# A change to a kernel

A Trainium2 kernel in raw Bass for eight cores. Each change is traced through the code before it is run; then its result is given, and at the end why.

## The inputs

From the reference program:

~~~python
kernel_name = 'mk_recurrent_d2_jaxref_1024_00ef1f'
~~~

The reference program's inputs, by name, type and shape, before any split over the cores:

~~~text
L0_attn_x: float32 [8, 2048, 1024]
L0_attn_W_in: float32 [1024, 2080]
L0_attn_w_conv: float32 [4, 1, 2080]
L0_attn_b_conv: float32 [2080]
L0_attn_theta: float32 [1, 1, 32, 32, 4]
L0_attn_decay_slopes: float32 [28]
L0_attn_anchor_slopes: float32 [4]
L0_attn_score_scale: float32 [32]
L0_attn_deriv_logits: float32 [3]
L0_attn_norm_scale: float32 [256]
L0_attn_W_re: float32 [128, 32]
L0_attn_W_im: float32 [128, 32]
L0_attn_W_out: float32 [1024, 1024]
L0_ffn_weight: float32 [1024, 1024]
L0_ffn_bias: float32 [1024]
L0_ffn_delta_w: float32 [1024, 32]
L0_ffn_delta_act: float32 [1]
L1_attn_Wqkv: float32 [3072, 1024]
L1_attn_bqkv: float32 [3072]
L1_attn_Wqa: float32 [1024, 1024]
L1_attn_bqa: float32 [1024]
L1_attn_Wka: float32 [1024, 1024]
L1_attn_bka: float32 [1024]
L1_attn_Wd: float32 [1024, 1024]
L1_attn_bd: float32 [1024]
L1_ffn_gate_w: float32 [8, 1024]
L1_ffn_wg: float32 [8, 1024, 256]
L1_ffn_wu: float32 [8, 1024, 256]
L1_ffn_wd: float32 [8, 256, 1024]
~~~

## The kernel

This version passes the check below. Parts that the changes do not touch are left out, as marked.

~~~python
import numpy as np
import ml_dtypes
import concourse.bass as bass
import concourse.mybir as mybir
from concourse.bass_utils import run_bass_kernel_spmd
F32 = mybir.dt.float32
BF16 = mybir.dt.bfloat16
U32 = mybir.dt.uint32
U16 = mybir.dt.uint16
AF = mybir.ActivationFunctionType
ALU = mybir.AluOpType
AX = mybir.AxisListType
BF16NP = ml_dtypes.bfloat16
T = 2048
D = 1024
NT = T // 128
ND = D // 128
MAGIC = float(np.float32(1.5 * 2 ** 23))
LN2 = float(np.log(2.0))
TWO_PI = float(2 * np.pi)
XW = ND * T + 128
ENGINES = ("sync", "tensor", "vector", "scalar", "gpsimd")
OWN = {"tensor": "te", "vector": "dve", "scalar": "act", "gpsimd": "gp"}
class KB:
    def __init__(self):
        self.nc = bass.Bass("TRN2", target_bir_lowering=False)
        self.H = {}
        self.q = {e: [] for e in ENGINES}
        self.counts = {}
        self.sb = {}
        self._ctx = []
        self.semnames = []
        self.passed = {e: {} for e in ENGINES}
        self.slots = []
    def din(self, name, shape, dt=F32):
        self.H[name] = self.nc.dram_tensor(name, list(shape), dt,
                                           kind="ExternalInput").ap()
        return self.H[name]
    def dout(self, name, shape, dt=F32):
        self.H[name] = self.nc.dram_tensor(name, list(shape), dt,
                                           kind="ExternalOutput").ap()
        return self.H[name]
    def dtmp(self, name, shape, dt=F32):
        self.H[name] = self.nc.dram_tensor(name, list(shape), dt,
                                           kind="Internal").ap()
        return self.H[name]
    def S(self, name, shape, dtype):
        cm = self.nc.sbuf_tensor(name, list(shape), dtype)
        h = cm.__enter__()
        self._ctx.append(cm)
        self.sb[name] = h
        return h
    def PSUM(self, name, shape=(128, 512), dtype=F32):
        cm = self.nc.psum_tensor(name, list(shape), dtype)
        h = cm.__enter__()
        self._ctx.append(cm)
        return h
    def sem(self, *names):
        self.semnames.extend(names)
    def marker(self):
        return len(self._ctx)
    def free_to(self, mark):
        while len(self._ctx) > mark:
            cm = self._ctx.pop()
            cm.__exit__(None, None, None)
    def do(self, eng, f):
        return (OWN[eng], self.op(eng, f, OWN[eng]))
    def need(self, eng, *toks):
        for t in toks:
            if t is not None and self.passed[eng].get(t[0], 0) < t[1]:
                self.passed[eng][t[0]] = t[1]
                self.wait(eng, t[0], t[1])
    def dma(self, eng, slot, f):
        if slot not in self.slots:
            self.slots.append(slot)
            self.sem(slot)
        if self.cnt(slot):
            self.need(eng, (slot, self.cnt(slot)))
        self.counts[slot] = self.cnt(slot) + 16
        self.q[eng].append(
            lambda E, _f=f, _s=slot: _f(E[eng]).then_inc(E["S"][_s], 16))
        return (slot, self.counts[slot])
    def barrier(self, name="ph", but=()):
        but = [t[0] for t in but]
        for s in ["te", "act", "dve", "gp"] + self.slots:
            if self.cnt(s) and s not in but:
                self.need("sync", (s, self.cnt(s)))
        v = self.op("sync", lambda e: e.nop(), name)
        for eng in ("tensor", "vector", "scalar", "gpsimd"):
            self.wait(eng, name, v)
        return v
    def op(self, eng, f, inc=None, n=1):
        if inc is None:
            self.q[eng].append(lambda E, _f=f: _f(E[eng]))
            return None
        self.counts[inc] = self.counts.get(inc, 0) + n
        v = self.counts[inc]
        self.q[eng].append(
            lambda E, _f=f, _s=inc, _n=n: _f(E[eng]).then_inc(E["S"][_s], _n))
        return v
    def cnt(self, sem):
        return self.counts.get(sem, 0)
    def wait(self, eng, sem, val):
        assert val <= self.cnt(sem), (sem, val, self.cnt(sem))
        self.q[eng].append(
            lambda E, _s=sem, _v=val: E[eng].wait_ge(E["S"][_s], _v))
    def finalize(self):
        nc = self.nc
        semctx = []
        S = {}
        for n in self.semnames:
            cm = nc.semaphore(n)
# ... lines 113 to 116 left out
        E = {"S": S}
        def runner(engname):
            def _run(eng):
                E[engname] = eng
                for f in self.q[engname]:
                    f(E)
            return _run
# ... lines 124 to 160 left out
def host_l0_inputs(inputs):
# ... lines 162 to 170 left out
    h["l0_wconv_sr"] = np.ascontiguousarray(np.tile(wc[:, 2048:2080].T, (4, 1)))
    h["l0_bconv_r"] = np.ascontiguousarray(
        inputs["L0_attn_b_conv"][:2048].reshape(16, 128).T)
    h["l0_bconv_sr"] = np.ascontiguousarray(np.tile(
        inputs["L0_attn_b_conv"][2048:2080].reshape(32, 1), (4, 1)))
    h["l0_slopes"] = np.ascontiguousarray(np.tile(np.concatenate(
        [inputs["L0_attn_decay_slopes"], inputs["L0_attn_anchor_slopes"]]
    ).reshape(32, 1), (4, 1)))
    h["l0_score"] = np.ascontiguousarray(np.tile(
# ... lines 180 to 219 left out
    kb = KB()
# ... lines 221 to 235 left out
    kb.PSALL = kb.PSUM("PS", (128, 4096))
# ... lines 237 to 256 left out
    kb.barrier(but=kb.t_pw + kb.t_d2)
# ... lines 258 to 260 left out
    do, need = kb.do, kb.need
# ... lines 262 to 277 left out
def emit_l0_ffn(kb):
    H, sb, do, need, dma = kb.H, kb.sb, kb.do, kb.need, kb.dma
    PS = kb.PSALL
    xn_fm, g0 = sb["xn_fm"], sb["g0"]
    NP = NT // 2
# ... lines 283 to 311 left out
    wv = H["L0_ffn_weight"].rearrange("(k n p) d -> k p n d", p=128, n=2)
    xv = H["x0"].rearrange("(k n p) d -> k p n d", p=128, n=2)
    def load_pair(n, after=None):
        src = wv[n] if n < 4 else xv[n - 4]
        need("sync", after)
        return dma("sync", f"s_xt{n % 3}", lambda e, _n=n, _s=src: e.dma_start(
            out=xt[_n % 3][:].rearrange("p (n d) -> p n d", n=2), in_=_s))
# ... lines 319 to 338 left out
    kb.t_wz = {n: emit_wz_load(kb, n, None) for n in range(3)}
# ... lines 340 to 353 left out
    t_sp = do("scalar", lambda e: e.activation(svec[:, 7:8], svec[:, 7:8], AF.Ln,
                                               bias=1.0, scale=1.0))
    def quant(src, out, n, f_s, wide, after, early=None, late=None):
        amax, scl, rs = qs[:, 0:64], qs[:, 64:128], qs[:, 128:192]
        s3 = src.rearrange("p (b k) -> p b k", k=32)
        a = qa[:, 0:2 * D]
        a3 = a.rearrange("p (b k) -> p b k", k=32)
# ... lines 361 to 424 left out
    def stats(p):
        n, L = p + 4, lst[:, p * 16:(p + 1) * 16]
        need("scalar", t_xt[n], t_init)
        for j in range(2):
            for k, fn in enumerate((AF.Identity, AF.Square)):
                need("scalar", t_junk[0])
                t = t_junk[0] = do("scalar", lambda e, _j=j, _k=k, _f=fn: e.activation(
                    junk[:], xt[n % 3][:, _j * D:(_j + 1) * D], _f, bias=0.0,
                    scale=1.0, accum_out=L[:, 2 * _k + _j:2 * _k + _j + 1]))
        t_raw[p] = t
    def moments(p):
        L = lst[:, p * 16:(p + 1) * 16]
# ... lines 437 to 454 left out
    def shift(p):
        L = lst[:, p * 16:(p + 1) * 16]
        need("vector", t_raw[p])
        t_stat[p] = do("vector", lambda e: e.tensor_tensor(
            L[:, 12:14], L[:, 4:6], L[:, 10:12], ALU.mult))
# ... lines 460 to 473 left out
        kb.t_xt_last = t_f
# ... lines 475 to 483 left out
    def first_norm():
        shift(0)
        normalize(0)
        moments(1)
# ... lines 488 to 630 left out
    WT = 512
# ... lines 632 to 689 left out
    def rows(name, dst, r0, src, after):
        need("sync", after)
        return [dma("sync", f"s_{name}{j}", lambda e, _j=j: e.dma_start(
            out=dst[r0:r0 + 32, _j * WT:(_j + 1) * WT],
            in_=src[_j * 32:(_j + 1) * 32, :])) for j in range(4)]
    kb.t_pw = rows("pw", sb["pw_bf"], 0, pw_r, t_w)
    kb.t_d2 = rows("dh", sb["d2"], 0, dh, t) + rows("dl", sb["d2"], 32, dl, t_d)
def emit_wz_load(kb, n, after):
    it, kind = n // 2, n % 2
    fc = it % 8 + 8 * kind
    kb.need("gpsimd", after)
    return kb.dma("gpsimd", f"s_wz{n % 3}", lambda e: e.dma_start(
        out=kb.sb[f"wz{n % 3}"][:], in_=kb.H["l0_wz"][fc]))
def emit_l0_attn(kb):
    H, sb, do, need, dma = kb.H, kb.sb, kb.do, kb.need, kb.dma
    PS = kb.PSALL
# ... lines 706 to 708 left out
    W = 1024
    two = range(2)
# ... lines 711 to 732 left out
    PY, PM = PS[:, 2048:3072], PS[:, 3072:4096]
    t_wz, t_wout = kb.t_wz, None
    ring = {"n": 0, "free": [None, None]}
    def pair():
        k = ring["n"] % 2
        ring["n"] += 1
        need("tensor", ring["free"][k])
        return k, PS[:, k * 1024:(k + 1) * 1024]
    NI = 16
# ... lines 742 to 831 left out
    def turn_1(s):
        it, m = divmod(s, 4)
        c, b = it % 8, it % 2
        th = thd[:, c * 4 + m:c * 4 + m + 1]
        need("scalar", t_xv[it], t_abs.get(s - 2))
        t_u[s] = do("scalar", lambda e: e.activation(
            frac[s % 2][:], xv[b][:], AF.Identity, bias=sb["magic"][:, 0:1],
            scale=th))
    def turn_2(s):
        need("vector", t_u[s])
        return do("vector", lambda e: e.tensor_scalar(
            out=frac[s % 2][:], in0=frac[s % 2][:], scalar1=MAGIC, scalar2=None,
            op0=ALU.subtract))
    def turn_3(s, t):
        it, m = divmod(s, 4)
        c, b = it % 8, it % 2
        th = thd[:, c * 4 + m:c * 4 + m + 1]
        need("vector", t)
        t_frac[s] = do("vector", lambda e: e.scalar_tensor_tensor(
            out=frac[s % 2][:], in0=xv[b][:], scalar=th, in1=frac[s % 2][:],
            op0=ALU.mult, op1=ALU.subtract))
        if m == 3:
            t_xvfree[b] = t_frac[s]
    def sincos(s):
        k = s % 2
        need("scalar", t_frac[s], t_mul.get(s - 2), t_afrfree[0])
        t_sin[s] = do("scalar", lambda e: e.activation(
            sn[k][:], frac[k][:], AF.Sin, bias=0.0, scale=TWO_PI))
        t_abs[s] = do("scalar", lambda e: e.activation(
            afr[:], frac[k][:], AF.Abs, bias=0.0, scale=1.0))
        need("scalar", t_abs[s])
        t_afrfree[0] = t_cos[s] = do("scalar", lambda e: e.activation(
            cn[k][:], afr[:], AF.Sin, bias=sb["halfpi"][:, 0:1], scale=-TWO_PI))
    def values(s, r):
        it = s // 4
        need("vector", t_cos[s], t_pp[it], t_vrfree[r])
        src = cn if r == 0 else sn
        t_mul[s] = do("vector", lambda e: e.tensor_tensor(
            vr[r][:], pp[it % 2][:], src[s % 2][:], ALU.mult))
        return t_mul[s]
# ... lines 872 to 886 left out
    def squares(s):
        k = s % 2
        need("scalar", t_scan[s], t_pe.get(s - 2))
        for r in two:
            t_sq[s] = do("scalar", lambda e, _r=r: e.activation(
                sq[_r][k][:], cs[_r][k][:], AF.Square, bias=0.0, scale=1.0))
# ... lines 893 to 926 left out
    def scale_of(it):
        need("scalar", t_msq[it], t_grfree[0], t_afrfree[0])
        t = do("scalar", lambda e: e.activation(afr[:], PM, AF.Ln, bias=0.0,
                                                scale=1.0 / 256.0))
        t_mfree[0] = t
        need("scalar", t)
        t_afrfree[0] = t_rn[it] = do("scalar", lambda e: e.activation(
            rn[:], afr[:], AF.Exp, bias=0.0, scale=-0.5))
# ... lines 935 to 950 left out
    def y_of(h, c):
        if h == 0:
            return yh[:, c * W:(c + 1) * W]
        if c < 2:
            return yhx[:, c * W:(c + 1) * W]
        return g0[:, (c - 2) * D:(c - 1) * D]
    def bufs(i):
        k = max(i - 7, 0) % 3
        return (*sums_x[k], k, i - 1 if i <= 7 else i - 3 if k == 0 or i > 9 else None)
    def load_x(i):
        _, x, k, last = bufs(i)
        if k:
            need("sync", t_frac[63], t_u[63], t_abs[63])
        need("sync", t_add.get(last))
        t_x[i] = dma("sync", f"s_xr{k}", lambda e: e.dma_start(out=x[:], in_=xr[i]))
# ... lines 966 to 979 left out
        if last is not None and last in t_store:
# ... lines 981 to 991 left out
    def sums(i):
        g, L = bufs(i)[0], lst1[:, i * 8:(i + 1) * 8]
        need("scalar", t_add[i], t_afrfree[0])
        t = do("scalar", lambda e: e.activation(
            afr[:], g[:], AF.Identity, bias=0.0, scale=1.0, accum_out=L[:, 0:1]))
        need("scalar", t)
        t_afrfree[0] = t_sum[i] = do("scalar", lambda e: e.activation(
            afr[:], g[:], AF.Square, bias=0.0, scale=1.0, accum_out=L[:, 1:2]))
    def moments(i):
        L = lst1[:, i * 8:(i + 1) * 8]
# ... lines 1002 to 1012 left out
    def inv_std(i):
        L = lst1[:, i * 8:(i + 1) * 8]
        need("scalar", t_rs[i])
        t = do("scalar", lambda e: e.activation(
            L[:, 4:5], L[:, 3:4], AF.Ln, bias=sb["epst"][:, 0:1], scale=1.0))
        need("scalar", t)
        t_rs[i] = do("scalar", lambda e: e.activation(
            L[:, 5:6], L[:, 4:5], AF.Exp, bias=0.0, scale=-0.5))
    def normalize(i):
        g, L = bufs(i)[0], lst1[:, i * 8:(i + 1) * 8]
        need("vector", t_rs[i], t_mul1[i], t_add[i])
        t = t_tp1[i] = do("vector", lambda e: e.tensor_scalar(
            out=g0[:, i * D:(i + 1) * D], in0=g[:], scalar1=L[:, 2:3],
            scalar2=L[:, 5:6], op0=ALU.add, op1=ALU.mult))
        need("sync", t, t_zmm[15 if i < 8 else 31])
        src = g0[:, i * D:(i + 1) * D].rearrange("p (c q) -> p c q", q=128)
        dst = bass.AP(xn_fm, i * 128, [[XW, 128], [T, ND], [1, 128]])
        t_tp[i] = dma("sync", f"s_tp{i % 4}", lambda e: e.dma_start_transpose(
            dst, src))
# ... lines 1032 to 1041 left out
    NS = 4 * NI
# ... lines 1043 to 1116 left out
def host_l1_consts():
    c = {}
    P = np.zeros((128, 128), BF16NP)
# ... lines 1120 to 1137 left out
    c["c_wmask"] = np.ascontiguousarray(np.tile(band, (1, 6)))
# ... lines 1139 to 1148 left out
    def chunks(wT, n):
        return np.ascontiguousarray(
            wT.reshape(8, 128, n, 128).transpose(2, 1, 0, 3).reshape(n, 128, 1024))
    def resident(wT):
        return np.ascontiguousarray(
            wT.reshape(8, 128, -1).transpose(1, 0, 2).reshape(128, -1))
# ... lines 1155 to 1175 left out
def emit_l1(kb):
    H, sb, do, need, dma = kb.H, kb.sb, kb.do, kb.need, kb.dma
    RQ = kb.S("RQ", (128, 8 * T), BF16)
    RK = kb.S("RK", (128, 8 * T), BF16)
    RV = kb.S("RV", (128, NT * 16 * 65), BF16)
# ... lines 1181 to 1194 left out
    kb.t_l1c = t_c
# ... lines 1196 to 1199 left out
    kb.t_l1i = do("vector", lambda e: e.memset(sb["ones64b"][:], 1.0))
# ... lines 1201 to 1204 left out
def emit_moe(kb):
    H, sb, do, need, dma = kb.H, kb.sb, kb.do, kb.need, kb.dma
    PS = kb.PSALL
    X, G = sb["xn_fm"], sb["g0"]
    inter = [sb["RQ"], sb["RK"]]
    wd = sb["RV"]
    two = range(2)
# ... lines 1212 to 1229 left out
    def load_wgu(e_, after):
        need("gpsimd", after)
        return dma("gpsimd", f"s_wgu{e_ % 2}", lambda e: e.dma_start(
            out=wgu[e_ % 2][:], in_=H["l1_wgu"][e_]))
    t_wgu = {0: kb.t_wgu0, 1: load_wgu(1, None)}
    t_wd = []
    def load_wd(k, after):
        need("gpsimd", after)
        t_wd.append(dma("gpsimd", f"s_wd{k}", lambda e: e.dma_start(
            out=wd[:, k * 4096:(k + 1) * 4096],
            in_=H["l1_wdn"][:, k * 4096:(k + 1) * 4096])))
# ... lines 1241 to 1243 left out
    LG = PS[:, 3584:3712]
# ... lines 1245 to 1273 left out
    t_m = dma("sync", "s_msk", lambda e: e.dma_start(
        out=bass.AP(H["masks"].tensor, 0, [[128, 128], [1, 128]]), in_=msk[:]))
    need("sync", t_m)
    def load_mask(e_, after):
        need("sync", after)
        return dma("sync", f"s_mb{e_ % 2}", lambda e: e.dma_start(
            out=mb[e_ % 2][:],
            in_=bass.AP(H["masks"].tensor, e_ * T, [[0, 128], [1, T]])))
    t_mb = {e_: load_mask(e_, None) for e_ in two}
    t_relu, t_um, t_int = {}, {-1: v}, {}
    for e_ in range(8):
        w = wgu[e_ % 2]
        need("tensor", t_wgu[e_])
        for tt in range(4):
# ... lines 1288 to 1290 left out
            for f in range(4):
                for dc in range(8):
                    g = (lambda e, _w=w, _f=f, _d=dc, _b=bb, _t=tt: e.matmul(
                        PS[:, _b + _f * 512:_b + (_f + 1) * 512],
                        _w[:, _d * 512 + _f * 128:_d * 512 + (_f + 1) * 128],
                        X[:, _d * T + _t * 512:_d * T + (_t + 1) * 512],
                        start=(_d == 0), stop=(_d == 7)))
                    t = (do("tensor", g) if f in (1, 3) and dc == 7
                         else kb.op("tensor", g))
                if f == 1:
# ... lines 1301 to 1304 left out
            need("vector", t, t_mb[e_], t_int.get(n - 1))
            v = t_um[n] = do("vector", lambda e, _b=bb, _e=e_, _t=tt: e.tensor_tensor(
                um[:].rearrange("p (d q) -> p d q", d=2),
                PS[:, _b + 1024:_b + 2048].rearrange("p (d q) -> p d q", d=2),
                mb[_e % 2][:, _t * 512:(_t + 1) * 512].unsqueeze(1)
                .broadcast_to([128, 2, 512]), ALU.mult))
            need("vector", v, t_relu[n])
            v = do("vector", lambda e, _n=n: e.tensor_tensor(
                um[:], um[:], rl[_n % 2][:], ALU.mult))
            need("vector", v)
            dst = bass.AP(inter[e_ // 4], (e_ % 4) * 2 * T + tt * 512,
                          [[8 * T, 128], [T, 2], [1, 512]])
            t_int[n] = do("vector", lambda e, _n=n, _d=dst: e.tensor_tensor(
                _d, um[:].rearrange("p (d q) -> p d q", d=2),
                rl[_n % 2][:].rearrange("p (d q) -> p d q", d=2), ALU.mult))
        if e_ == 1:
            need("vector", *t_b, kb.t_l1i)
            for k, nm in enumerate(("bvh", "bdh")):
                for r in (0, 32):
                    v = do("vector", lambda e, _k=k, _r=r, _n=nm: e.tensor_copy(
                        sb[_n][_r:_r + 1, :], bf_f[_r:_r + 1, _k * 1024:(_k + 1) * 1024]))
                need("vector", v)
                kb.t_bias1 = do("vector", lambda e, _k=k, _n=nm: e.tensor_tensor(
                    sb[_n][32:33, :], bf_f[32:33, _k * 1024:(_k + 1) * 1024],
                    sb[_n][32:33, :], ALU.subtract))
        if e_ + 2 < 8:
# ... lines 1331 to 1337 left out
    for i in range(NT):
        bb = 1024 * (i % 4)
        need("tensor", t_sil.get(i - 4), t_relu[30 + i % 2], t_um[30 + i % 2])
        for s in two:
            for kc in range(16):
                f = (lambda e, _i=i, _s=s, _k=kc, _b=bb: e.matmul(
                    PS[:, _b + _s * 512:_b + (_s + 1) * 512],
                    inter[_k // 8][:, (_k % 8) * T + _i * 128:
                                   (_k % 8) * T + (_i + 1) * 128],
                    wd[:, _k * 1024 + _s * 512:_k * 1024 + (_s + 1) * 512],
                    start=(_k == 0), stop=(_k == 15)))
                t = do("tensor", f) if (s, kc) == (1, 15) else kb.op("tensor", f)
        need("scalar", t)
        t_sil[i] = do("scalar", lambda e, _i=i, _b=bb: e.activation(
            G[:, _i * D:(_i + 1) * D], PS[:, _b:_b + 1024], AF.Silu,
            bias=0.0, scale=1.0))
    return [t_int[31], t_relu[31], t_um[31], t_gu], t, t_sil
def emit_attn(kb, t_gu, t_down, t_sil):
    H, sb, do, need, dma = kb.H, kb.sb, kb.do, kb.need, kb.dma
    PS = kb.PSALL
    X, G, RQ, RK, RV = sb["xn_fm"], sb["g0"], sb["RQ"], sb["RK"], sb["RV"]
    two = range(2)
    NW = 2
    A3 = kb.S("A3", (128, 3 * 3072), BF16)
    wp = [sb["wgu0"][:, i * 1024:(i + 1) * 1024] for i in range(NW)]
    mark = kb.marker()
    raw = [sb["wgu0"][:, 2048 + i * 1024:3072 + i * 1024] for i in two]
    sqr = [kb.S(f"sqr{i}", (128, 1024), BF16) for i in two]
    mark2 = kb.marker()
    cosf = kb.S("cosf", (128, T), BF16)
    sinf = kb.S("sinf", (128, T), BF16)
    wv = RK[:, 0:8192]
    rt = kb.S("rt", (128, 1024), BF16)
    need("sync", *t_gu)
    need("gpsimd", *t_gu)
    t_cos = [dma("sync", "s_" + n, lambda e, _n=n, _t=t: e.dma_start(
        out=_t[:], in_=H[_n][:, :])) for n, t in (("c_cosf", cosf), ("c_sinf", sinf))]
    def chunk(n):
        return n if n < 16 else 16 + (n - 16) // 2 + 8 * (n % 2 == 0)
    def load_wp(n, after):
        need("gpsimd", after)
        return dma("gpsimd", f"s_wp{n % NW}", lambda e: e.dma_start(
            out=wp[n % NW], in_=H["l1_wproj"][chunk(n)]))
    t_wp = {n: load_wp(n, None) for n in range(NW)}
    need("gpsimd", t_down)
    t_wv = [dma("gpsimd", f"s_wv{s}", lambda e, _s=s: e.dma_start(
        out=wv[:, _s * 4096:(_s + 1) * 4096], in_=H["l1_wv"][_s])) for s in two]
    need("tensor", *kb.t_l1c, kb.t_l1i, *[t_sil[i] for i in range(12, 16)])
    need("scalar", *kb.t_l1c, *t_gu)
    need("vector", t_down)
    st = {"raw": [None, None], "sqr": [None, None], "rt": None,
          "z": [None, None], "sq": [None, None], "rot": None, "nrm": None, "n": 0}
    late = []
    def project(oc, rhs, dst, col, rope):
        for hf in two:
            half(oc, hf, rhs, dst[:, (oc % 8) * T + hf * 1024:
                                  (oc % 8) * T + (hf + 1) * 1024], col, rope)
    def half(oc, hf, rhs, o, col, rope):
        w, p, n = wp[oc % NW], oc % 8, st["n"]
        st["n"] += 1
        b = n % 2
        need("tensor", t_wp[oc], st["z"][b])
        for s in two:
            for dc in range(8):
# ... lines 1402 to 1406 left out
                t = do("tensor", f) if (s, dc) == (1, 7) else kb.op("tensor", f)
        if hf == 1 and oc + NW < 32:
            t_wp[oc + NW] = load_wp(oc + NW, t)
        need("scalar", t, st["raw"][b])
        a = st["z"][b] = do("scalar", lambda e: e.activation(
            raw[b][:] if rope else o, PS[:, b * 1024:(b + 1) * 1024], AF.Identity,
            bias=sb["bproj"][:, oc:oc + 1], scale=1.0))
        def turn():
            v = a
            if rope:
                need("tensor", a, st["rot"])
                for s in two:
                    t = do("tensor", lambda e, _s=s: e.matmul(
                        PS[:, 2048 + _s * 512:2560 + _s * 512], sb["rot"][:],
                        raw[b][:, _s * 512:(_s + 1) * 512], start=True, stop=True))
                need("vector", t, *t_cos, st["rt"])
                v = st["rot"] = do("vector", lambda e: e.tensor_tensor(
                    rt[:], PS[:, 2048:3072], sinf[:, hf * 1024:(hf + 1) * 1024],
                    ALU.mult))
                v1 = do("vector", lambda e: e.tensor_tensor(
                    raw[b][:], raw[b][:], cosf[:, hf * 1024:(hf + 1) * 1024],
                    ALU.mult))
                need("vector", v, v1)
                v = do("vector", lambda e: e.tensor_tensor(o, raw[b][:], rt[:],
                                                           ALU.add))
                st["rt"] = st["raw"][b] = v
            need("scalar", v, st["sqr"][b])
            st["sq"][b] = do("scalar", lambda e: e.activation(
                sqr[b][:], o, AF.Square, bias=0.0, scale=1.0))
        def norm():
            need("tensor", st["sq"][b], st["nrm"])
            for s in two:
                t = do("tensor", lambda e, _s=s: e.matmul(
                    PS[0:16, 3072 + _s * 512:3584 + _s * 512],
                    sb["sel"][:, p * 16:(p + 1) * 16],
                    sqr[b][:, _s * 512:(_s + 1) * 512], start=True, stop=True))
            st["sqr"][b] = t
            need("vector", t)
            st["nrm"] = do("vector", lambda e: e.tensor_reduce(
                sb["mx"][:, col + 2 * p + hf:col + 2 * p + hf + 1],
                PS[0:16, 3072:4096], AX.X, ALU.max))
        if len(late) == 2:
            late.pop(0)[1]()
        if late:
            late[-1][0]()
        late.append((turn, norm))
    def settle_late():
        if len(late) == 2:
            late.pop(0)[1]()
        for f in late.pop(0):
            f()
    def bound(col, out):
        nm = sb["nm"]
        need("vector", st["nrm"])
        do("vector", lambda e: e.tensor_reduce(nm[:, 0:1], sb["mx"][:, col:col + 16],
                                               AX.X, ALU.max))
        v = do("vector", lambda e: e.tensor_reduce(
            nm[:, 1:2], sb["mx"][:, col + 16:col + 32], AX.X, ALU.max))
        need("vector", v)
        v = do("vector", lambda e: e.tensor_tensor(nm[:, 2:3], nm[:, 0:1],
                                                   nm[:, 1:2], ALU.mult))
        need("scalar", v)
        a = do("scalar", lambda e: e.activation(nm[:, 3:4], nm[:, 2:3], AF.Ln,
                                                bias=0.0, scale=1.0))
        need("scalar", a)
        a = do("scalar", lambda e: e.activation(nm[:, 4:5], nm[:, 3:4], AF.Exp,
                                                bias=sb["ln8"][:, 0:1], scale=0.5))
        need("vector", a)
        v = do("vector", lambda e: e.tensor_scalar(
            out=sb["dg16"][:], in0=sb["eye16"][:], scalar1=nm[:, 4:5], scalar2=-1.0,
            op0=ALU.mult, op1=ALU.mult))
        need("tensor", v)
        t = do("tensor", lambda e: e.matmul(PS[:, 3072:3088], sb["ones16"][:],
                                            sb["dg16"][:], start=True, stop=True))
        need("vector", t)
        return do("vector", lambda e: e.tensor_copy(out[:], PS[:, 3072:3088]))
    for oc in range(8):
        project(oc, lambda o: X[:, o:o + 512], RQ, 0, True)
    settle_late()
    t_one = do("vector", lambda e: e.memset(
        bass.AP(RV, 64, [[NT * 1040, 128], [65, NT * 16], [1, 1]]), 1.0))
    t_v = {}
    need("tensor", *t_wv, kb.t_bias1)
    for i in range(NT):
        b = i % 2
        need("tensor", st["z"][b], t_v.get(i - 2))
        for s in two:
            o = PS[:, b * 1024 + s * 512:b * 1024 + (s + 1) * 512]
            kb.op("tensor", lambda e, _o=o, _s=s: e.matmul(
                _o, sb["ones64b"][:], sb["bvh"][:, _s * 512:(_s + 1) * 512],
                start=True, stop=False))
            for dc in range(8):
                f = (lambda e, _o=o, _i=i, _s=s, _d=dc: e.matmul(
                    _o, X[:, _d * T + _i * 128:_d * T + (_i + 1) * 128],
                    wv[:, _s * 4096 + _d * 512:_s * 4096 + (_d + 1) * 512],
                    start=False, stop=(_d == 7)))
                t = do("tensor", f) if (s, dc) == (1, 7) else kb.op("tensor", f)
        eng = "scalar" if i % 2 else "vector"
        need(eng, t, t_one)
        dst = bass.AP(RV, i * 1040, [[NT * 1040, 128], [65, 16], [1, 64]])
        src = PS[:, b * 1024:(b + 1) * 1024].rearrange("p (h d) -> p h d", d=64)
        if eng == "scalar":
            t_v[i] = do(eng, lambda e, _d=dst, _s=src: e.activation(
                _d, _s, AF.Identity, bias=0.0, scale=1.0))
        else:
            t_v[i] = do(eng, lambda e, _d=dst, _s=src: e.tensor_copy(_d, _s))
    need("vector", t_v[15], t_v[14])
    st["z"] = [t_v[14], t_v[15]]
    for oc in range(8, 16):
        project(oc, lambda o: X[:, o:o + 512], RK, 16, True)
    settle_late()
    t_b1 = bound(0, sb["negb1"])
    kb.barrier()
    kb.free_to(mark2)
    wmask = X[:, 15360:15360 + 864]
    pw = [kb.S(f"pw{i}", (128, 6 * 256), BF16) for i in range(3)]
    rw = [kb.S(f"rw{i}", (128, 6), F32) for i in two]
    t_wm = dma("sync", "s_wmask", lambda e: e.dma_start(
        out=wmask, in_=H["c_wmask"][:, :]))
    def a3(p, o):
        return (X, p * 3072 + o, XW) if p < 5 else (A3, (p - 5) * 3072 + o, 9216)
    t_e, t_m, t_pv, t_n = {}, {}, {}, {}
    need("scalar", t_b1)
    need("vector", t_wm)
    groups = [(0, 6), (6, 12), (12, 16)]
    def win_scores(n):
        h, (j0, j1) = n // 3, groups[n % 3]
        p, r, b = h // 2, (h % 2) * 64, n % 2
        need("tensor", t_e.get(n - 2))
        for j in range(j0, j1):
            w = 144 if j < 15 else 128
            o = b * 1024 + ((j - j0) // 3) * 512 + ((j - j0) % 3) * 144
            t = do("tensor", lambda e, _o=o, _w=w, _j=j: e.matmul(
                PS[:, _o:_o + _w],
                RK[r:r + 64, p * T + _j * 128:p * T + (_j + 1) * 128],
                RQ[r:r + 64, p * T + _j * 128:p * T + _j * 128 + _w],
                start=True, stop=True, tile_position=(r, 0)))
        need("scalar", t, t_pv.get(n - 2))
        if j1 == 16:
            t = do("tensor", lambda e, _o=o + 128: e.matmul(
                PS[:, _o:_o + 16], RK[r:r + 64, p * T + 15 * 128:p * T + 16 * 128],
                RQ[r:r + 64, p * T + 15 * 128:p * T + 15 * 128 + 16],
                start=True, stop=True, tile_position=(r, 0)))
            need("scalar", t)
        k = j1 - j0
        for c0, nb, nj in ((0, 2, 3),) if k == 6 else ((0, 1, 3), (3, 1, 1)):
            t_e[n] = do("scalar", lambda e, _c=c0, _b=nb, _j=nj: e.activation(
                bass.AP(pw[n % 3], _c * 256, [[1536, 128], [768, _b], [256, _j], [1, 144]]),
                bass.AP(PS, b * 1024 + (_c // 3) * 512,
                        [[4096, 128], [512, _b], [144, _j], [1, 144]]), AF.Exp,
                bias=sb["negb1"][:, h:h + 1], scale=0.125))
        need("vector", t_e[n])
        p3 = pw[n % 3][:, 0:k * 256].rearrange("p (j c) -> p j c", c=256)[:, :, 0:144]
        t_m[n] = do("vector", lambda e: e.tensor_tensor(
            p3, p3, wmask[:, 0:k * 144].rearrange("p (j c) -> p j c", c=144), ALU.mult))
    def win_values(n):
        h, (j0, j1) = n // 3, groups[n % 3]
        p, r, b = h // 2, h % 2, n % 2
        ob = 2048 + 512 * b
        need("tensor", t_m[n], t_n.get(n - 2))
        for j in range(j0, j1):
            o = ob + (j - j0) * 65
            v = RV[:, j * 1040 + h * 65:j * 1040 + (h + 1) * 65]
            f = (lambda e, _o=o, _j=j, _v=v: e.matmul(
                PS[:, _o:_o + 65], pw[n % 3][:, (_j - j0) * 256:(_j - j0) * 256 + 128],
                _v, start=True, stop=(_j == 0)))
            t = do("tensor", f) if j == 0 else kb.op("tensor", f)
            if j > 0:
                src = (pw[n % 3][:, (j - j0) * 256 - 128:(j - j0) * 256] if j > j0
                       else pw[(n - 1) % 3][:, 5 * 256 + 128:6 * 256])
                v = RV[:, (j - 1) * 1040 + h * 65:(j - 1) * 1040 + (h + 1) * 65]
                t = do("tensor", lambda e, _o=o, _p=src, _v=v: e.matmul(
                    PS[:, _o:_o + 65], _p, _v, start=False, stop=True))
        t_pv[n] = t
        k = j1 - j0
        O3 = PS[:, ob:ob + k * 65].rearrange("p (j d) -> p j d", d=65)
        need("vector", t, t_n.get(n - 2))
        v = do("vector", lambda e: e.reciprocal(
            rw[b][:, 0:k], O3[:, :, 64:65].rearrange("p j d -> p (j d)")))
        need("vector", v)
        ten, o, w = a3(p, j0 * 192 + r * 128)
        dst = bass.AP(ten, o, [[w, 128], [192, k], [1, 64]])
        t_n[n] = do("vector", lambda e: e.tensor_tensor(
            dst, O3[:, :, 0:64], rw[b][:, 0:k].unsqueeze(2).broadcast_to([128, k, 64]),
            ALU.mult))
        if n % 6 == 5:
            ten, o, w = a3(p, 0)
            need("gpsimd", t_n[n], *t_af[-2:])
            for hf in two:
                for r in two:
                    g = do("gpsimd", lambda e, _r=r, _h=hf: e.tensor_copy(
                        bass.AP(sb["wgu0"], 2048 + _h * 1024 + _r * 64,
                                [[4096, 128], [128, 8], [1, 64]]),
                        bass.AP(ten, o + _h * 1536 + _r * 128,
                                [[w, 128], [192, 8], [1, 64]])))
                need("sync", g)
                src = raw[hf].rearrange("p (i q) -> p i q", q=128)
                d = RQ[:, p * T + hf * 1024:p * T + (hf + 1) * 1024].rearrange(
                    "p (i q) -> p i q", q=128)
                t_af.append(dma("sync", f"s_af{p}{hf}", lambda e, _d=d, _s=src:
                                e.dma_start_transpose(_d, _s)))
    t_af = []
    for k in range(3):
        do("vector", lambda e, _k=k: e.memset(pw[_k][:], 0.0))
    for ten, w, k in ((X, XW, 80), (A3, 9216, 48)):
        t_ones = do("vector", lambda e, _t=ten, _w=w, _k=k: e.memset(
            bass.AP(_t, 64, [[_w, 128], [192, _k], [1, 64]]), 1.0))
    need("scalar", t_ones)
    win_scores(0)
    for n in range(48):
        if n + 1 < 48:
            win_scores(n + 1)
        win_values(n)
    kb.free_to(mark)
    NB = 3
    NP = 5
    pt = [kb.S(f"pt{i}", (128, 1024), BF16)[:] for i in two] + raw
    pt.append(X[:, 15360:16384])
    nf = [kb.S(f"nf{i}", (128, 512), F32) for i in two]
    rf = [kb.S(f"rf{i}", (128, 512), F32) for i in two]
# ... lines 1627 to 1631 left out
    half2 = kb.S("half2", (128, 2), F32)
    wdT = RQ[:, 0:8192]
    yio = RQ[:, 8192:16384].bitcast(F32)
    xo = [yio[:, i * 2048:i * 2048 + 1024] for i in two]
    yo = [yio[:, i * 2048 + 1024:i * 2048 + 2048] for i in two]
    QA, KA = RK, RV
    x1v = H["x1"].rearrange("(n p) d -> n p d", p=128)
    outv = H["out"].rearrange("(n p) d -> n p d", p=128)
    old = [t_e[46], t_e[47], t_m[46], t_m[47], t_pv[46], t_pv[47], t_n[46], t_n[47],
           *t_af]
    need("vector", *old)
    need("scalar", *old)
    do("vector", lambda e: e.memset(hb[:], 0.0))
    v = do("vector", lambda e: e.memset(half2[:], 0.0))
    need("vector", v)
    for r in two:
        do("vector", lambda e, _r=r: e.memset(
            half2[_r * 64:_r * 64 + 64, _r:_r + 1], 1.0))
        do("vector", lambda e, _r=r: e.memset(
            hb[_r * 64:_r * 64 + 64, _r * 64:_r * 64 + 64], 1.0))
    t_set = do("vector", lambda e: e.memset(onesf, 1.0))
    need("tensor", *t_af, t_n[47], t_n[46], t_e[46], t_e[47], t_set, t_ones)
    ring = {"n": 0}
    t_x = {}
    def buf():
        k = ring["n"]
        ring["n"] += 1
        if k >= NB:
            need("tensor", *t_x[k - NB])
        return k, (k % NB) * 1024
    t_ev, t_s2, t_nm, t_red, t_nb, t_nb1 = {}, {}, {}, {}, {}, {}
    def unit(u):
        p, j = divmod(u, 8)
        n = 16 + u // 4
        k, base = buf()
        if u < 64:
            w = wp[n % NW]
            need("tensor", t_wp[n])
            for dc in range(8):
                f = (lambda e, _d=dc: e.matmul(
                    PS[:, base:base + 512], w[:, _d * 128:(_d + 1) * 128],
                    RQ[:, _d * T + (u % 4) * 512:_d * T + (u % 4 + 1) * 512],
                    start=(_d == 0), stop=(_d == 7)))
                t = do("tensor", f) if dc == 7 else kb.op("tensor", f)
            if u % 4 == 3 and n + NW < 32:
                t_wp[n + NW] = load_wp(n + NW, t)
            t_unit[0] = t
            dst = (KA if j < 4 else QA)[:, p * T + (u % 4) * 512:
                                        p * T + (u % 4 + 1) * 512]
            need("vector", t)
            t_ev[u] = do("vector", lambda e: e.tensor_scalar(
                out=dst, in0=PS[:, base:base + 512],
                scalar1=sb["bproj"][:, chunk(n):chunk(n) + 1], scalar2=None,
                op0=ALU.add))
            t_x[k] = (t_ev[u],)
            unit_sq.append((u, dst))
        if u > 0:
            need("tensor", t_s2[u - 1])
            t_nm[u - 1] = t = do("tensor", lambda e: e.matmul(
                PS[:, base + 512:base + 1024], hb[:], sq2[(u - 1) % 2][:],
                start=True, stop=True))
            need("vector", t, t_nb1.get((u - 1) // 8 - 2))
            c = ((u - 1) // 8 % 2) * 8 + (u - 1) % 8
            t_red[u - 1] = do("vector", lambda e: e.tensor_reduce(
                nmx[:, c:c + 1], PS[:, base + 512:base + 1024], AX.X, ALU.max))
            t_x[k] = (t_red[u - 1],)
    t_unit = [None]
    unit_sq = []
    def settle_square():
        while unit_sq:
            u, dst = unit_sq.pop()
            need("scalar", t_ev[u], t_nm.get(u - 2))
            t_s2[u] = do("scalar", lambda e: e.activation(
                sq2[u % 2][:], dst, AF.Square, bias=0.0, scale=1.0))
    def bound_1(p):
        c = (p % 2) * 8
        need("vector", t_red[8 * p + 7])
        for k in two:
            v = do("vector", lambda e, _k=k: e.tensor_reduce(
                nbt[:, _k:_k + 1], nmx[:, c + 4 * _k:c + 4 * _k + 4], AX.X, ALU.max))
        t_nb1[p] = v
        need("vector", v)
        v = do("vector", lambda e: e.tensor_tensor(
            nbt[:, 2:3], nbt[:, 0:1], nbt[:, 1:2], ALU.mult))
        need("scalar", v)
        a = do("scalar", lambda e: e.activation(nbt[:, 3:4], nbt[:, 2:3], AF.Ln,
                                                bias=0.0, scale=1.0))
        need("scalar", a)
        a = do("scalar", lambda e: e.activation(nbt[:, 4:5], nbt[:, 3:4], AF.Exp,
                                                bias=0.0, scale=0.5))
        need("vector", a)
        t_nb[p] = do("vector", lambda e: e.tensor_scalar(
            out=nbt[:, 6:8], in0=half2[:], scalar1=nbt[:, 4:5],
            scalar2=-0.125 / 64.0, op0=ALU.mult, op1=ALU.mult))
    def bound_2(p):
        k, base = buf()
        need("tensor", t_nb[p])
        t = do("tensor", lambda e: e.matmul(PS[:, base:base + 2], onesf,
                                            nbt[:, 6:8], start=True, stop=True))
        need("vector", t)
        v = do("vector", lambda e: e.tensor_copy(
            sb["negb2"][:, 2 * p:2 * p + 2], PS[:, base:base + 2]))
        t_x[k] = (v,)
        t_b2[p] = v
# ... lines 1736 to 1741 left out
    t_fin = {}
    def scores(p, b, k2):
        slots = [buf() for _ in two]
        blocks, o = [], 0
        need("tensor", t_ev[8 * p + 7])
        for kt in (2 * k2, 2 * k2 + 1):
            off = max(0, kt - 4 * b) * 128
            w = 512 - off
            if o // 512 != (o + w - 1) // 512:
                o = 512
            blocks.append((kt, off, w, o))
            for r, (k, base) in enumerate(slots):
                t_sc[r] = do("tensor", lambda e, _k=kt, _o=base + o, _f=off, _w=w,
                             _r=64 * r: e.matmul(
                                 PS[:, _o:_o + _w],
                                 KA[_r:_r + 64, p * T + _k * 128:p * T + (_k + 1) * 128],
                                 QA[_r:_r + 64, p * T + b * 512 + _f:
                                    p * T + b * 512 + _f + _w],
                                 start=True, stop=True, tile_position=(_r, 0)))
            o += w
        out = []
        for r, (k, base) in enumerate(slots):
            g = npt[0] % NP
            npt[0] += 1
            need("scalar", t_sc[r], t_pt[g], t_b2[p])
            tok = do("scalar", lambda e, _g=g, _o=o, _b=base, _h=2 * p + r:
                     e.activation(
                         pt[_g][:, 0:_o], PS[:, _b:_b + _o], AF.Exp,
                         bias=sb["negb2"][:, _h:_h + 1], scale=0.125))
            t_x[k] = (tok,)
            if 2 * k2 >= 4 * b:
                need("vector", tok)
                for _, _, _, o1 in blocks:
                    tok = do("vector", lambda e, _g=g, _o=o1: e.tensor_tensor(
                        pt[_g][:, _o:_o + 128], pt[_g][:, _o:_o + 128],
                        sb["cmask"][:], ALU.mult))
            out.append((2 * p + r, b, g, blocks, tok))
        return out
    def weigh(h, b, g, blocks, tok):
        p, r = h // 2, h % 2
        ob = 3072 + 512 * r
        need("tensor", tok)
        for kt, off, w, o in blocks:
            ten, a0, wid = a3(p, kt * 192 + r * 64)
            sta = ten[:, a0:a0 + 128]
            if kt == 0:
                need("tensor", t_bank[r])
            last = kt == 4 * b + 3
            t = do("tensor", lambda e, _s=sta, _o=o, _w=w, _f=off, _t=kt,
                   _l=last: e.matmul(
                       PS[:, ob + _f:ob + _f + _w], _s, pt[g][:, _o:_o + _w],
                       start=(_t == 0), stop=_l))
        t_pt[g] = t
        if last:
            q = nfin[0] // 2 % 2
            nfin[0] += 1
            n0, d0 = (0, 64) if r == 0 else (64, 0)
            need("vector", t, t_nf[q])
            v = do("vector", lambda e: e.tensor_copy(
                nf[q][n0:n0 + 64, :], PS[n0:n0 + 64, ob:ob + 512]))
            need("scalar", v, t_nf[q])
            t_bank[r] = do("scalar", lambda e: e.activation(
                rf[q][n0:n0 + 64, :], PS[d0:d0 + 64, ob:ob + 512], AF.Ln,
                bias=0.0, scale=1.0))
            if r == 1:
                need("scalar", t_bank[1])
                unscaled.append((b, p, q, do("scalar", lambda e: e.activation(
                    rf[q][:], rf[q][:], AF.Exp, bias=0.0, scale=-1.0))))
    unscaled = []
    def settle_scale():
        while unscaled:
            b, p, q, t = unscaled.pop()
            need("vector", t)
            t_fin[(b, p)] = t_nf[q] = do("vector", lambda e: e.tensor_tensor(
                QA[:, p * T + b * 512:p * T + (b + 1) * 512], nf[q][:], rf[q][:],
                ALU.mult))
    t_y, t_o, t_x1 = {}, {}, {}
    order_y = []
    def dense(i, s):
        b, c = i // 4, i % 4
        if s == 0:
            order_y.append(i)
        n = len(order_y) - 1
        y, x = yo[n % 2], xo[n % 2]
        prev = order_y[n - 2] if n > 1 else None
        if s == 0:
            need("sync", t_y.get(prev), t_unit[0])
            t_x1[i] = dma("sync", f"s_xo{n % 2}", lambda e: e.dma_start(
                out=x, in_=x1v[i]))
        k, base = buf()
        need("tensor", t_fin[(b, 7)], t_wdT[0])
        o = PS[:, base:base + 512]
        kb.op("tensor", lambda e: e.matmul(
            o, sb["ones64b"][:], sb["bdh"][:, s * 512:(s + 1) * 512],
            start=True, stop=False))
        for p in range(8):
            a = p * T + b * 512 + c * 128
            f = (lambda e, _p=p, _a=a: e.matmul(
                o, QA[:, _a:_a + 128],
                wdT[:, _p * 1024 + s * 512:_p * 1024 + (s + 1) * 512],
                start=False, stop=(_p == 7)))
            t = do("tensor", f) if p == 7 else kb.op("tensor", f)
        need("vector", t, t_o.get(prev))
        if n < 2:
            need("vector", t_unit[0])
        v = do("vector", lambda e: e.tensor_tensor(
            y[:, s * 512:(s + 1) * 512], o,
            G[:, i * D + s * 512:i * D + (s + 1) * 512], ALU.mult))
        t_x[k] = (v,)
        need("vector", v, t_x1[i])
        t_y[i] = do("vector", lambda e: e.tensor_tensor(
            y[:, s * 512:(s + 1) * 512], y[:, s * 512:(s + 1) * 512],
            x[:, s * 512:(s + 1) * 512], ALU.add))
        if s == 1:
            need("sync", t_y[i])
            t_o[i] = dma("sync", f"s_out{n % 2}", lambda e: e.dma_start(
                out=outv[i], in_=y))
    t_wdT = [None]
    for u in range(10):
        unit(u)
        settle_square()
        if u == 8:
            bound_1(0)
        if u == 9:
            bound_2(0)
    steps = [(p, 3, k2) for p in range(8) for k2 in range(8)]
    steps += [(p, b, k2) for p in range(8) for b in (2, 0) for k2 in range(2 * b + 2)]
    steps += [(p, 1, k2) for p in range(8) for k2 in range(4)]
    halves = {72 + 7 * j: (12 + j // 2, j % 2) for j in range(8)}
    halves.update({130 + 15 * j // 8: (8 * (j < 8) + j // 2 % 4, j % 2)
                   for j in range(16)})
    held = []
    for s, (p, b, k2) in enumerate(steps):
        u = s + 10
        if u <= 64:
            unit(u)
        if u == 64:
            need("gpsimd", t_unit[0])
            t_wdT[0] = dma("gpsimd", "s_wdT", lambda e: e.dma_start(
                out=wdT, in_=H["l1_wdT"][:, :]))
        if s in halves:
            dense(*halves[s])
        fresh = scores(p, b, k2)
        settle_square()
        settle_scale()
        if u % 8 == 0 and u <= 64:
            bound_1(u // 8 - 1)
        if u % 8 == 1 and 8 < u <= 65:
            bound_2(u // 8 - 1)
        for args in held:
            weigh(*args)
        held = fresh
    for args in held:
        weigh(*args)
    settle_scale()
    done = set(halves.values())
    for i in (0, 1, 2, 3, 4, 5, 6, 7):
        for s in two:
            if (i, s) not in done:
                dense(i, s)
    need("sync", *[t_o[i] for i in order_y[-2:]])
def kernel(**inputs):
    consts = host_consts()
    consts.update(host_l1_consts())
    x = np.ascontiguousarray(inputs["L0_attn_x"])
    base = {}
    base.update(host_l0_inputs(inputs))
    base.update(host_l1_inputs(inputs))
    shapes = {k: v.shape for k, v in base.items()}
    base.update({k: np.ascontiguousarray(v) for k, v in consts.items()})
    in_maps = []
    for c in range(8):
# ... lines 1914 to 1916 left out
    kb = build(consts, shapes)
# ... lines 1918 to 1921 left out
~~~

## The check

Each version is built for the chip and then run in the instruction-level simulator with its race detector on. The run must end, and the outputs must be finite and agree with the reference within bounds. A version can fail by a data race, a semaphore race, a deadlock, NaN or inf, wrong values, a read of memory that it has not written, or a refusal by the build. The simulator fills memory that was never written with NaN and refuses most reads of bytes that still belong to an earlier tile.

## Change 1, to the kernel above

~~~diff
--- before.py
+++ after.py
@@ -1366,7 +1366,7 @@
     mark2 = kb.marker()
     cosf = kb.S("cosf", (128, T), BF16)
     sinf = kb.S("sinf", (128, T), BF16)
-    wv = RK[:, 0:8192]
+    wv = A3[:, 0:8192]
     rt = kb.S("rt", (128, 1024), BF16)
     need("sync", *t_gu)
     need("gpsimd", *t_gu)
@@ -1379,7 +1379,6 @@
         return dma("gpsimd", f"s_wp{n % NW}", lambda e: e.dma_start(
             out=wp[n % NW], in_=H["l1_wproj"][chunk(n)]))
     t_wp = {n: load_wp(n, None) for n in range(NW)}
-    need("gpsimd", t_down)
     t_wv = [dma("gpsimd", f"s_wv{s}", lambda e, _s=s: e.dma_start(
         out=wv[:, _s * 4096:(_s + 1) * 4096], in_=H["l1_wv"][_s])) for s in two]
     need("tensor", *kb.t_l1c, kb.t_l1i, *[t_sil[i] for i in range(12, 16)])
@@ -1445,16 +1444,11 @@
             st["nrm"] = do("vector", lambda e: e.tensor_reduce(
                 sb["mx"][:, col + 2 * p + hf:col + 2 * p + hf + 1],
                 PS[0:16, 3072:4096], AX.X, ALU.max))
-        if len(late) == 2:
+        if len(late) == 3:
             late.pop(0)[1]()
         if late:
             late[-1][0]()
         late.append((turn, norm))
-    def settle_late():
-        if len(late) == 2:
-            late.pop(0)[1]()
-        for f in late.pop(0):
-            f()
     def bound(col, out):
         nm = sb["nm"]
         need("vector", st["nrm"])
@@ -1482,10 +1476,24 @@
         return do("vector", lambda e: e.tensor_copy(out[:], PS[:, 3072:3088]))
     for oc in range(8):
         project(oc, lambda o: X[:, o:o + 512], RQ, 0, True)
-    settle_late()
+    for oc in range(8, 16):
+        project(oc, lambda o: X[:, o:o + 512], RK, 16, True)
+    def window_buffers():
+        kb.free_to(mark2)
+        for i in range(3):
+            kb.S(f"pw{i}", (128, 6 * 256), BF16)
+        for i in two:
+            kb.S(f"rw{i}", (128, 6), F32)
+        need("vector", st["rt"])
+        for i in range(3):
+            do("vector", lambda e, _i=i: e.memset(sb[f"pw{_i}"][:], 0.0))
+        need("sync", st["sqr"][0])
+        return dma("sync", "s_wmask", lambda e: e.dma_start(
+            out=sqr[0][:, 0:864], in_=H["c_wmask"][:, :]))
     t_one = do("vector", lambda e: e.memset(
         bass.AP(RV, 64, [[NT * 1040, 128], [65, NT * 16], [1, 1]]), 1.0))
     t_v = {}
+    t_b1 = None
     need("tensor", *t_wv, kb.t_bias1)
     for i in range(NT):
         b = i % 2
@@ -1501,6 +1509,14 @@
                     wv[:, _s * 4096 + _d * 512:_s * 4096 + (_d + 1) * 512],
                     start=False, stop=(_d == 7)))
                 t = do("tensor", f) if (s, dc) == (1, 7) else kb.op("tensor", f)
+        if i == 0:
+            late.pop(0)[1]()
+            late[-1][0]()
+        elif late:
+            late.pop(0)[1]()
+        elif t_b1 is None:
+            t_b1 = bound(0, sb["negb1"])
+            t_wm = window_buffers()
         eng = "scalar" if i % 2 else "vector"
         need(eng, t, t_one)
         dst = bass.AP(RV, i * 1040, [[NT * 1040, 128], [65, 16], [1, 64]])
@@ -1510,22 +1526,13 @@
                 _d, _s, AF.Identity, bias=0.0, scale=1.0))
         else:
             t_v[i] = do(eng, lambda e, _d=dst, _s=src: e.tensor_copy(_d, _s))
-    need("vector", t_v[15], t_v[14])
-    st["z"] = [t_v[14], t_v[15]]
-    for oc in range(8, 16):
-        project(oc, lambda o: X[:, o:o + 512], RK, 16, True)
-    settle_late()
-    t_b1 = bound(0, sb["negb1"])
-    kb.barrier()
-    kb.free_to(mark2)
-    wmask = X[:, 15360:15360 + 864]
-    pw = [kb.S(f"pw{i}", (128, 6 * 256), BF16) for i in range(3)]
-    rw = [kb.S(f"rw{i}", (128, 6), F32) for i in two]
-    t_wm = dma("sync", "s_wmask", lambda e: e.dma_start(
-        out=wmask, in_=H["c_wmask"][:, :]))
+    pw, rw, wmask = [sb[f"pw{i}"] for i in range(3)], [sb["rw0"], sb["rw1"]], sqr[0]
+    need("tensor", st["rt"], t_v[14], t_v[15])
+    need("scalar", st["rt"])
+    need("vector", t)
     def a3(p, o):
         return (X, p * 3072 + o, XW) if p < 5 else (A3, (p - 5) * 3072 + o, 9216)
-    t_e, t_m, t_pv, t_n = {}, {}, {}, {}
+    t_e, t_m, t_pv, t_n, t_ones = {}, {}, {}, {}, {}
     need("scalar", t_b1)
     need("vector", t_wm)
     groups = [(0, 6), (6, 12), (12, 16)]
@@ -1580,6 +1587,10 @@
         t_pv[n] = t
         k = j1 - j0
         O3 = PS[:, ob:ob + k * 65].rearrange("p (j d) -> p j d", d=65)
+        if n % 6 == 0:
+            ten, o, w = a3(p, 64)
+            one = bass.AP(ten, o, [[w, 128], [192, 16], [1, 64]])
+            t_ones[p] = do("vector", lambda e: e.memset(one, 1.0))
         need("vector", t, t_n.get(n - 2))
         v = do("vector", lambda e: e.reciprocal(
             rw[b][:, 0:k], O3[:, :, 64:65].rearrange("p j d -> p (j d)")))
@@ -1606,12 +1617,6 @@
                 t_af.append(dma("sync", f"s_af{p}{hf}", lambda e, _d=d, _s=src:
                                 e.dma_start_transpose(_d, _s)))
     t_af = []
-    for k in range(3):
-        do("vector", lambda e, _k=k: e.memset(pw[_k][:], 0.0))
-    for ten, w, k in ((X, XW, 80), (A3, 9216, 48)):
-        t_ones = do("vector", lambda e, _t=ten, _w=w, _k=k: e.memset(
-            bass.AP(_t, 64, [[_w, 128], [192, _k], [1, 64]]), 1.0))
-    need("scalar", t_ones)
     win_scores(0)
     for n in range(48):
         if n + 1 < 48:
@@ -1650,7 +1655,7 @@
         do("vector", lambda e, _r=r: e.memset(
             hb[_r * 64:_r * 64 + 64, _r * 64:_r * 64 + 64], 1.0))
     t_set = do("vector", lambda e: e.memset(onesf, 1.0))
-    need("tensor", *t_af, t_n[47], t_n[46], t_e[46], t_e[47], t_set, t_ones)
+    need("tensor", *t_af, t_n[47], t_n[46], t_e[46], t_e[47], t_set, t_ones[7])
     ring = {"n": 0}
     t_x = {}
     def buf():
@@ -1864,29 +1869,30 @@
             bound_1(0)
         if u == 9:
             bound_2(0)
-    steps = [(p, 3, k2) for p in range(8) for k2 in range(8)]
-    steps += [(p, b, k2) for p in range(8) for b in (2, 0) for k2 in range(2 * b + 2)]
-    steps += [(p, 1, k2) for p in range(8) for k2 in range(4)]
-    halves = {72 + 7 * j: (12 + j // 2, j % 2) for j in range(8)}
-    halves.update({130 + 15 * j // 8: (8 * (j < 8) + j // 2 % 4, j % 2)
-                   for j in range(16)})
+    steps = [(p, b, k2) for p in range(8) for b in (3, 2) for k2 in range(2 * b + 2)]
+    steps += [(p, b, k2) for b in (0, 1) for p in range(8) for k2 in range(2 * b + 2)]
+    halves = {114 + 45 * j // 23: ((12, 8, 0)[j // 8] + j // 2 % 4, j % 2)
+              for j in range(24)}
     held = []
+    u = 9
     for s, (p, b, k2) in enumerate(steps):
-        u = s + 10
-        if u <= 64:
-            unit(u)
-        if u == 64:
-            need("gpsimd", t_unit[0])
-            t_wdT[0] = dma("gpsimd", "s_wdT", lambda e: e.dma_start(
-                out=wdT, in_=H["l1_wdT"][:, :]))
+        fresh_unit = (s + 1) * 8 // 14 > s * 8 // 14 and u < 65
+        if fresh_unit:
+            u += 1
+            if u <= 64:
+                unit(u)
+            if u == 64:
+                need("gpsimd", t_unit[0])
+                t_wdT[0] = dma("gpsimd", "s_wdT", lambda e: e.dma_start(
+                    out=wdT, in_=H["l1_wdT"][:, :]))
         if s in halves:
             dense(*halves[s])
         fresh = scores(p, b, k2)
         settle_square()
         settle_scale()
-        if u % 8 == 0 and u <= 64:
+        if fresh_unit and u % 8 == 0:
             bound_1(u // 8 - 1)
-        if u % 8 == 1 and 8 < u <= 65:
+        if fresh_unit and u % 8 == 1 and u > 9:
             bound_2(u // 8 - 1)
         for args in held:
             weigh(*args)
~~~

### Trace

1. The diff, in order.
 - `wv` moves from RK to A3[:, 0:8192]; gpsimd loses `need("gpsimd", t_down)`.
 - `late` holds three entries instead of two; `settle_late` goes.
 - K projections run before V. `window_buffers()` frees cosf/sinf/rt, allocates pw0-2 and rw0-1, memsets pw and loads the mask into sqr[0].
 - V trips i=0..3 carry the leftover norms, one turn, and `bound`.
 - The K block after V, the barrier and the X-hosted wmask go; three `need` lines replace them.
 - Ones are memset per pair in `win_values`; `t_ones` becomes a dict; the pw memsets and `need("scalar", t_ones)` go.
 - `steps`, `halves` and the unit pacing change.

2. A3 as wv. It has 9216 columns, so 8192 fit. Can the gpsimd load hit bytes still in use by the MoE? gpsimd runs `need("gpsimd", *t_gu)` first, which covers t_int[31], t_relu[31], t_um[31] and the last gate/up matmul. `t_down` protected RK (`inter[1]`); RK is now first written by vector, after `need("vector", t_down)`. The V matmuls wait on `*t_wv`. The window's first A3 write (p=5) comes on vector after `need("vector", t)`, where t is the V matmul of i=15. Covered.

3. The `late` ring with two sqr buffers. Half n runs norm(n-3), then turn(n-1).
 - n=1: turn(0). n=2: turn(1). n=3: norm(0), then turn(2), which writes sqr[0] after waiting on `st["sqr"][0]`, the norm(0) matmul.
 - n=17: norm(14) reads sqr[0] using `st["sq"][0]` from turn(14); then turn(16) overwrites it.
 - n=31: norm(28), turn(30). Left over: 29, 30, 31, with 31 not turned.
 - V i=0: norm(29) on sqr[1], then turn(31) on sqr[1]. i=1: norm(30). i=2: norm(31). i=3: `late` is empty, so bound runs.
 Each norm finds its own square in `st["sq"][b]`. `col`, `p` and `hf` belong to each `half` call, so the mx columns are right across the Q/K change. `raw[b]` at half n waits on turn(n-2), emitted in half n-1.

4. PSUM in V. V uses columns 0-2047, rot 2048-3071, norm and bound 3072-4095. V i=0 and 1 wait on `st["z"][b]` of halves 30 and 31, later trips on t_v[i-2]. Bound's matmul follows the last norm reduce through vector, scalar and vector. All tokens are already emitted, so no cycle arises.

5. `window_buffers`. cosf, sinf and rt take 4096+4096+2048 = 10240 bytes; pw takes 9216, and rw 24 bytes each, so they fit the gap. All readers of the old tiles through the final add are on vector or precede it; `need("vector", st["rt"])` names turn(31). The mask DMA waits on `st["sqr"][0]`, norm(30)'s matmul, the last reader of sqr[0]. 864 columns fit 1024, and vector waits on `t_wm`.

6. Does scalar's exp wait for the pw memsets? `need("scalar", st["rt"])` and `t_b1` are both earlier than the memsets. However tensor waits on t_v[14], a dve count emitted at i=14, above the three memsets of i=3. Every vector op here increments by one, so that count includes them. The exp waits on the resulting score matmul. The order closes transitively, and the zeros in columns 144-255 stay for the shifted reads.

7. Window entry without the barrier. Tensor waits on st["rt"] (RQ/RK complete, rot bank read), t_v[14] and t_v[15] (RV complete, banks 0-3 read). Vector waits on the last V matmul before writing X. negb1 is covered by t_b1. gpsimd's raw writes wait on t_n, later than every turn. Vector's uses of cmask and bproj follow scalar or tensor tokens, and both of those engines waited on t_l1c.

8. The barrier also made sync wait on every DMA slot. Does the x1 load in `dense` need that against the x1 stores of the first layer? The stores and the section changes are in omitted lines. Those lines leave it open; nothing printed shows an unordered access.

9. Ones. For p=0..7, n=6p memsets 16 blocks of 64 with stride 192 at offset 64, the same columns as the old 80 and 48 blocks. The reassigned `ten, o, w` only precede later uses that recompute them; the gpsimd closures exist only at n%6==5. The matmuls took `_o=o` as a default. Tensor later waits on t_ones[7], whose dve count includes the others. wmask in sqr[0] is freed later, but `old` holds t_m[46] and t_m[47], which scalar and vector wait on. pt's X[:,15360:16384] was last read by V, before those tokens.

10. Unit pacing. u after step s is 9+(s+1)*8//14, capped at 65. u=10 comes at s=1. u=8p+9 comes at s=14p-1, where `bound_2(p)` runs, and scores(p) begins at s=14p. p=1: s=13 and 14. p=7: s=97 and 98. `bound_1(7)` runs at u=64, s=96, after unit 64 sets t_red[63]. t_ev[8p+7] exists by then. No key is missing.

11. Steps: 8*14+16+32 = 160, the former count. Dense keys: j=0 at 114, j=8 at 129, j=16 at 145, j=23 at 159, all distinct. (7,3) ends at s=105, is weighed at 106 and settled at 107. (7,2) settles at 113, (7,0) at 129. Each is before its dense. wdT was issued at s=96, and t_unit[0] is unit 63. Rows 4-7 run after the final `settle_scale`.

12. Rings in attention. Each step's bufs record t_x before three more are taken. For b=0, last weighs come every two steps with a settle between, so nf[q] and t_nf[q] stay paired. t_fin writes only its own (p,b) block of QA, whose scores have finished.

13. Weighing. The riskiest new access is scalar's exp into pw over the former cosf bytes and the vector memsets; `need("tensor", st["rt"], t_v[14], t_v[15])` closes it through the score matmul. The residual doubt is what the removed barrier ordered for unseen DMAs. A pass is forecast.

Verdict before the run: it passes the check (chance of passing: 85 in 100).

### Result

The version passed the check. It also gave the right result on a Trainium2 chip.

## Why change 1 passed

A near version produced NaN or inf:

~~~text
NonfiniteError: dt.float32@PS_set+265216:[[4096, 64], [1, 512]]_acted has 16101 nan elements, 49.1363525390625%
~~~

From that version to this one:

~~~diff
--- before.py
+++ after.py
@@ -1590,6 +1590,6 @@
         if n % 6 == 0:
             ten, o, w = a3(p, 64)
-            t_ones[p] = do("vector", lambda e: e.memset(
-                bass.AP(ten, o, [[w, 128], [192, 16], [1, 64]]), 1.0))
+            one = bass.AP(ten, o, [[w, 128], [192, 16], [1, 64]])
+            t_ones[p] = do("vector", lambda e: e.memset(one, 1.0))
         need("vector", t, t_n.get(n - 2))
         v = do("vector", lambda e: e.reciprocal(
~~~

The easiest place to break is the new ones memset in `win_values`. `do` only queues a lambda, and `finalize`'s `_run` calls it after the emitting functions have returned. A name that the lambda reads free therefore has its last value in that call.

The same call later runs `ten, o, w = a3(p, j0 * 192 + r * 128)`. The memset exists only at n = 6p, where j0 = 0 and r = 0, so a late read gets the offset of `a3(p, 0)` instead of `a3(p, 64)`. `one = bass.AP(...)` builds the pattern before that reassignment, and `one` is assigned nowhere else.

In the near version the ones land in columns 0-63 of each 192-column block, and columns 64-127 keep old data, which for pair 0, the first that `weigh` finishes, is finite data in X. For r = 0, `weigh` uses columns 0-127 as stationary operand, so partitions 64-127 should hold the denominators. The message names offset 265216 = 64 × 4096 + 3072, with 64 partitions and 512 columns. That is exactly `PS[d0:d0 + 64, ob:ob + 512]` with `d0` = 64 and `ob` = 3072, read by `AF.Ln`. 16101 of 32768 values are NaN, likely from sums that came out negative.

The kernel before the change bound `_t=ten, _w=w, _k=k` as defaults. The deciding rule, Python's late binding, comes from the code. The near version on a chip: not run.

The trace in hindsight. The forecast was right, but the trace missed what keeps the memset correct. Step 9 is true of this code but incomplete: "The reassigned `ten, o, w` only precede later uses that recompute them". It does not say that the later reassignment in the same call would move a memset whose lambda read `ten, o, w` from offset 64 to offset 0; the early-built `one` prevents that. Step 13 therefore ranked the `pw` exp as riskiest, and its ordering does hold. Step 2's "last gate/up matmul" rests on left-out lines. Step 8 left the removed barrier's DMA waits open; the race-free simulator pass and the correct chip run show no fault from them. The recounted numbers in steps 3, 5, 10 and 11 stand.

To carry over. Where instructions are queued as lambdas and called later, check each free name of a new lambda for any reassignment further down the same function. An operand built beforehand under a name that is never reassigned, or bound as a default argument, is safe.
